# A change to a kernel

A Trainium2 kernel in raw Bass. Each change is traced through the code before it is run; then its result is given, and at the end why.

## The inputs

From the reference program:

~~~python
kernel_name = 'mk_vit_tower_cls_d1_tok_img1024_r4_28602a'
~~~

The reference program's inputs, by name, type and shape:

~~~text
x: float32 [8, 512, 256, 4]
cls_tok: float32 [1, 1, 256]
L0_tok_weight: float32 [256, 4]
L0_tok_weighted_sum: float32 [256, 256]
L0_attn_WQ: float32 [256, 256]
L0_attn_WK: float32 [256, 256]
L0_attn_WV: float32 [256, 256]
L0_attn_WO: float32 [256, 256]
L0_ffn_router_w: float32 [256, 8]
L0_ffn_router_b: float32 [8]
L0_ffn_w1: float32 [8, 256, 64]
L0_ffn_w2: float32 [8, 64, 1024]
L0_ffn_lin2_w: float32 [1024, 256]
L0_ffn_lin2_b: float32 [256]
~~~

## The kernel

This version passes the check below. Parts that the changes do not touch are left out, as marked.

~~~python
from contextlib import ExitStack
import concourse.bass as bass
from concourse import mybir
ALU = mybir.AluOpType
ACT = mybir.ActivationFunctionType
AX_X = mybir.AxisListType.X
F32 = mybir.dt.float32
F32R = mybir.dt.float32r
BF16 = mybir.dt.bfloat16
P = 128
B, S, IN, DD = 8, 512, 256, 4
D, NH, DK = 256, 16, 16
NE, RK, F = 8, 64, 1024
NT = S // P
KX = IN * DD // P
HT = D // P
NC = NE * RK // P
NF = F // P
# ... lines 19 to 21 left out
Q_PART = (0, 0, 1, 1, 0, 2)
K_PART = (0, 1, 0, 1, 2, 0)
STACK = DK * len(Q_PART)
MAX_UNITS = [(qt, h, n) for qt, n in ((0, 4), (1, 2), (2, 1), (3, 1)) for h in range(0, NH, n)]
EXP_UNITS = [[(j, 1) for j in range(4)], [(j, 1) for j in range(4)], [(0, 2), (2, 2)], [(0, 4)]]
N_EXP = 4 * sum(len(u) for u in EXP_UNITS)
S_TAIL = [("wo", 0), ("wo", 2), ("cls",), ("lt",), ("w1", 0), ("w1", 1), ("w1", 2)]
S_CLS, S_MAX = S_TAIL.index(("cls",)), len(S_TAIL)
S_MT = S_MAX + len(MAX_UNITS)
S_EXP = S_MT + 1
# ... lines 32 to 37 stand in the diff
UP_USES = [("zt1", 0), ("zt1", 1), ("qk", 0)]
def tail_uses(new, tiles):
    def filler(*uses):
        return list(uses) if new else []
    if tiles < NT:
        return filler(("qk", 1), ("qk", 2)) + [("att", 0), ("att", 1)] + filler(("qk", 3)) + [("wo", 0)] + filler(
            ("v", 0), ("v", 2)) + [("zt2", 0), ("zt2", 1), ("lt",), ("w1", 0), ("rt",), ("tt", 0)]
    out = filler(("qk", 1)) + [("bt", 3), ("att", 1)] + filler(("qk", 2), ("qk", 3), ("v", 0), ("v", 2)) + [("zt2", 0), ("zt2", 1)]
# ... lines 46 to 68 left out
assert BODY_USES % SLOTS == 0 and S_USES % SLOTS == 0
S_MISSING = [sum(n != S_CLS and n % SLOTS == i for n in range(S_MAX)) for i in range(SLOTS)]
OFFSET = {"pro": {u: n for n, u in enumerate(PRO_ORDER)},
          "body": {u: n + len(PRO_ORDER) for n, u in enumerate(BODY_ORDER)},
          "last": {u: n + len(PRO_ORDER) for n, u in enumerate(LAST_ORDER)},
          "end": {u: n + len(PRO_ORDER) + len(LAST_ORDER) - BODY_USES for n, u in enumerate(W2_USES)}}
def wait(eng, sem, value):
    if isinstance(value, int) and value <= 0:
        return
    eng.wait_ge(sem, value)
def first(b):
    return isinstance(b, int) and b == 0
def brought_up(nb):
    return ("pro", 0) if first(nb) else ("body", nb - 1)
def tail_of(b):
    if isinstance(b, int):
        return ("pro", 0) if b == 0 else ("body", b - 1) if b < B else ("last", B - 1)
    return ("body", b - 1)
# ... lines 87 to 89 left out
class Steps:
    def __init__(self, eng, sem):
        self.eng, self.sem, self.base, self.n = eng, sem, 0, 0
    def __call__(self, ins):
        self.n += 1
        ins.then_inc(self.sem, 1)
        self.eng.wait_ge(self.sem, self.base + self.n)
# ... lines 97 to 99 left out
    def end(self, turns, per):
        assert self.n == per, (self.n, per)
        self.base, self.n = 0, self.start + turns * per
def build(nc, x, cls_tok, weight, wsum, WQ, WK, WV, WO, rw, rb, w1, w2, lw, lb, out):
    ctx = ExitStack()
    with ctx:
        def sb(name, shape, dt=F32):
            return ctx.enter_context(nc.sbuf_tensor(name, shape, dt))
        def sem(name):
            return ctx.enter_context(nc.semaphore(name))
# ... lines 110 to 117 left out
        scratch = nc.dram_tensor("qk_parts", (3, 4 * P, S), BF16, kind="Internal").ap()
# ... lines 119 to 122 left out
        headmask = sb("headmask", [P, HT, NH])
        lower = sb("lower", [P, NE, NE], BF16)
        minus_half = sb("minus_half", [P, NT])
        select = sb("select", [P, NH], BF16)
# ... lines 127 to 133 left out
        w2_hi, w2_lo = sb("w2_hi", [P, NC, F], F32R), sb("w2_lo", [P, NC, F], F32R)
        lw_hi, lw_lo = sb("lw_hi", [P, NF, D], F32R), sb("lw_lo", [P, NF, D], F32R)
        bias = sb("bias", [P, D])
        vcls = sb("vcls", [P, NH, DK + 1])
        kc = sb("kc", [P, HT])
        kblk = sb("kblk", [P, HT, NH])
        z, tm, xin = overlay([("z", [P, NT, D], F32), ("tm", [P, 2, NE * RK], F32)], [("xin", [P, 2, IN * DD], F32)])
        parts, zT_hi, xT_hi, xT_lo = overlay([("parts", [P, 3, 4, S], BF16), ("zT_hi", [P, HT, S], F32R)],
# ... lines 142 to 144 left out
        x1 = sb("x1", [P, NT, D])
        zT_lo = sb("zT_lo", [P, HT, S], F32R)
# ... lines 147 to 151 left out
        w2_in, lw_in, qs, ks = overlay([("w2_in", [P, NC, F], F32), ("lw_in", [P, NF, D], F32)],
                                       [("qs", [P, NH, S], BF16), ("ks", [P, NH, S], BF16)])
        va = sb("va", [P, NT, NH, 2 * DK])
        cs = sb("cs", [P, NT, NH])
        top = sb("top", [P, NT, NH])
        mhl = sb("mhl", [P, NT, 2 * NH], BF16)
        msum = sb("msum", [P, NT, NH])
        mT, cmp1, cmp2 = overlay([("mT", [P, S], BF16)], [("cmp1", [P, NT, NE, NE], BF16), ("cmp2", [P, NT, NE, NE], BF16)])
        pcls = sb("pcls", [P, NT, NH])
        aT0 = sb("aT0", [P, S])
        aT1, ocls = overlay([("aT1", [P, S], F32)], [("ocls", [P, NT, NH, DK + 1], F32)])
        aT = (aT0, aT1)
        wtok, wq_in, wv_in, tT_hi, tT_lo, pt = overlay(
            [("wtok", [P, KX, D], F32), ("wq_in", [P, HT, 2 * D], F32), ("wv_in", [P, HT, D], F32)],
            [("tT_hi", [P, NC, S], F32R), ("tT_lo", [P, NC, S], F32R)], [("pt", [P, 2, 4, S], F32)])
        wsT, ws_sb, spread, wrep, spread4, w_sb, wT, g, g_hi, g_lo, ot, at, qT = overlay(
# ... lines 168 to 172 left out
            [("g", [P, 2, S], F32), ("g_hi", [P, 2, S], F32R), ("g_lo", [P, 2, S], F32R)],
            [("ot", [P, 2, S], F32), ("at", [P, NT, D], F32), ("qT", [P, HT, S], F32)])
        num = sb("num", [P, NT, 4, DK + 1])
        rden = sb("rden", [P, NT, 4])
        lgT = sb("lgT", [P, S])
# ... lines 178 to 183 left out
        s_full = [sem(f"s_full{i}") for i in range(SLOTS)]
        s_free = [sem(f"s_free{i}") for i in range(SLOTS)]
        d_full = [sem(f"d_full{i}") for i in range(SLOTS)]
        d_free = [sem(f"d_free{i}") for i in range(SLOTS)]
        tok_w, attn_w, cls_in, ffn_in, ffn_w, last_bias = (
            sem(n) for n in ("tok_w", "attn_w", "cls_in", "ffn_in", "ffn_w", "last_bias"))
        x_full = [sem(f"x_full{i}") for i in range(2)]
        consts = sem("consts")
        dve_step = sem("dve_step")
        identb_ready, stack_set, va_set = sem("identb_ready"), sem("stack_set"), sem("va_set")
        kblk_ready, vcls_ready = sem("kblk_ready"), sem("vcls_ready")
        hc_ready = sem("hc_ready")
        var_ready, rstd_ready = sem("var_ready"), sem("rstd_ready")
# ... lines 197 to 203 stand in the diff
        pv_used = sem("pv_used")
        pv_full, ot_ready = sem("pv_full"), sem("ot_ready")
        num_ready, at_ready = sem("num_ready"), sem("at_ready")
        bias_added = sem("bias_added")
        wq_hi_ready, wv_hi_ready, attn_split = sem("wq_hi_ready"), sem("wv_hi_ready"), sem("attn_split")
        wtok_ready, wtok_hi_ready = sem("wtok_ready"), sem("wtok_hi_ready")
        w2_hi_ready, lw_hi_ready, ffn_split = sem("w2_hi_ready"), sem("lw_hi_ready"), sem("ffn_split")
        tT_hi_ready = sem("tT_hi_ready")
        g_hi_ready, g_lo_ready = sem("g_hi_ready"), sem("g_lo_ready")
        lexp = sem("lexp")
        g_used = sem("g_used")
        lin_full, out_ready, out_stored = sem("lin_full"), sem("out_ready"), sem("out_stored")
        def d_at(part, name, b):
            if part in ("body", "last") and name in S_TAIL:
# ... lines 218 to 221 left out
        def s_at(n, b):
            i, k = n % SLOTS, n // SLOTS
            if not first(b) or n >= S_MAX:
# ... lines 225 to 244 left out
        def _(sp):
            def load_x(b, t):
                if t >= 2:
                    written(sp, brought_up(b)[0], ("xt", t - 2, 1), brought_up(b)[1])
                elif not first(b):
                    part, turn_ = tail_of(b - 1)
                    written(sp, part, ("tt", 0 if part == "pro" else NT - 1), turn_)
                sp.dma_start(xin[:, t % 2, :], x[b, t * P:(t + 1) * P, :]).then_inc(x_full[t % 2], 16)
            def stack(b):
# ... lines 254 to 271 stand in the diff
            sp.dma_start(ws_sb[:, :, :], wsum.rearrange("(a p) i -> p a i", p=P)).then_inc(tok_w, 16)
            sp.dma_start(w_sb[:, :, :], weight.rearrange("(a p) d -> p a d", p=P)).then_inc(tok_w, 16)
            sp.dma_start(hc[:, 0, :], cls_tok[0].broadcast_to([P, D])).then_inc(cls_in, 16)
            load_x(0, 0)
            load_x(0, 1)
            sp.dma_start(wq_in[:, :, 0:D], WQ.rearrange("(k p) n -> p k n", p=P)).then_inc(attn_w, 16)
            sp.dma_start(wq_in[:, :, D:2 * D], WK.rearrange("(k p) n -> p k n", p=P)).then_inc(attn_w, 16)
            sp.dma_start(wv_in[:, :, :], WV.rearrange("(k p) n -> p k n", p=P)).then_inc(attn_w, 16)
            sp.dma_start(wo[:, :, :], WO.rearrange("(k p) n -> p k n", p=P)).then_inc(attn_w, 16)
            sp.dma_start(rw_sb[:, :, :], rw.rearrange("(k p) n -> p k n", p=P)).then_inc(ffn_in, 16)
            sp.dma_start(rb_sb[:, :], rb.rearrange("(a n) -> a n", a=1).broadcast_to([P, NE])).then_inc(ffn_in, 16)
            for k in range(HT):
                sp.dma_start(w1_sb[:, k, :].rearrange("p (e r) -> p e r", r=RK),
                             w1[:, k * P:(k + 1) * P, :].rearrange("e p r -> p e r")).then_inc(ffn_in, 16)
            sp.dma_start(bias[:, :], lb.rearrange("(a n) -> a n", a=1).broadcast_to([P, D])).then_inc(last_bias, 16)
            load_x(0, 2)
            load_x(0, 3)
            sp.dma_start(w2_in[:, :, :], w2.rearrange("e r f -> (e r) f").rearrange("(c p) f -> p c f", p=P)).then_inc(ffn_w, 16)
            sp.dma_start(lw_in[:, :, :], lw.rearrange("(c p) n -> p c n", p=P)).then_inc(ffn_w, 16)
            stack(0)
            def turn(b, new=True):
# ... lines 293 to 295 left out
                if first(b):
                    sp.wait_ge(out_ready, 1)
                    sp.dma_start(out[:, 0, :], x1[0:B, 0, :]).then_inc(out_stored, 16)
# ... lines 299 to 305 left out
            with sp.Fori(1, B - 1) as b:
                turn(b)
            turn(B - 1, False)
            store(B - 1)
            sp.wait_ge(out_stored, 16 * (B + 1))
        @block.gpsimd
        def _(pool):
            G = nc.gpsimd
            step = Steps(pool, consts)
# ... lines 315 to 321 stand in the diff
                                 pattern=[[P, 4], [1, P]], channel_multiplier=-4))
            step(G.affine_select(out=spread[:, :, :], in_=spread[:, :, :], compare_op=ALU.is_ge, fill=0.0, base=3,
                            pattern=[[-P, 4], [-1, P]], channel_multiplier=4))
# ... lines 325 to 330 stand in the diff
            step(G.affine_select(out=headmask[:, :, :], in_=headmask[:, :, :], compare_op=ALU.is_ge, fill=0.0, base=DK - 1,
                            pattern=[[-P, HT], [DK, NH]], channel_multiplier=-1))
            step(G.memset(maskq[:, :], 0.0))
            step(G.memset(maskk[:, :], 0.0))
            step(G.affine_select(out=maskq[:, :], in_=maskq[:, :], compare_op=ALU.is_ge, fill=MASKED, base=0,
                            pattern=[[-1, P]], channel_multiplier=1))
            step(G.affine_select(out=maskk[:, :], in_=maskk[:, :], compare_op=ALU.is_ge, fill=MASKED, base=0,
                            pattern=[[1, P]], channel_multiplier=-1))
            step(G.memset(lower[:, :, :], 1.0))
            step(G.affine_select(out=lower[:, :, :], in_=lower[:, :, :], compare_op=ALU.is_gt, fill=0.0, base=0,
                            pattern=[[1, NE], [-1, NE]], channel_multiplier=0))
            sel = select[STACK:P, :]
            step(G.memset(sel, 0.0))
            step(G.affine_select(out=sel, in_=sel, compare_op=ALU.not_equal, fill=-1.0, base=0,
                                 pattern=[[-1, NH]], channel_multiplier=1))
            step(G.affine_select(out=sel, in_=sel, compare_op=ALU.not_equal, fill=-1.0, base=-NH,
                            pattern=[[-1, NH]], channel_multiplier=1))
            assert step.n == CONSTS
            def rsqrt(n, tiles):
                pool.wait_ge(var_ready, n + 1)
                G.tensor_tensor(rstd[:, 0:tiles], veps[:, 0:tiles], minus_half[:, 0:tiles], ALU.pow).then_inc(rstd_ready, 1)
            def third_parts(b, tiles):
# ... lines 353 to 359 stand in the diff
                if first(b):
                    pool.wait_ge(vcls_ready, 2)
                wait(pool, num_ready, 4 * b)
                G.tensor_tensor(ocls[:, :, :, :],
                                pcls[:, :, :].rearrange("p t (h a) -> p t h a", a=1).broadcast_to([P, NT, NH, DK + 1]),
                                vcls[:, :, :].rearrange("p (a h) d -> p a h d", a=1).broadcast_to([P, NT, NH, DK + 1]),
                                ALU.mult).then_inc(ocls_ready, 1)
            def add_bias(part, b, j, tiles):
                pool.wait_ge(z_ready, 2 * b + 5 if part == "body" else {"pro": 3, "last": 2 * B + 2}[part])
                if tiles == NT:
                    pool.wait_ge(z_late_ready, b + 1)
                if first(j):
                    pool.wait_ge(last_bias, 16)
                G.tensor_tensor(x1[:, 0:tiles, :], x1[:, 0:tiles, :],
                                bias[:, :].rearrange("p (a d) -> p a d", a=1).broadcast_to([P, tiles, D]),
                                ALU.add).then_inc(bias_added, 1)
            rsqrt(0, 1)
            rsqrt(1, NT)
            third_parts(0, (0, 1))
# ... lines 379 to 384 stand in the diff
                    rsqrt(2 * b + 3, NT)
                    third_parts(b + 1, (0, 1))
                rsqrt(2 * b + 4 if new else 2 * b + 3, NT)
                if new:
                    third_parts(b + 1, (2, 3))
                add_bias(part, b, b + 1, NT)
            turn("body", 0)
            with pool.Fori(1, B - 1) as b:
                turn("body", b)
            turn("last", B - 1, False)
        @block.scalar
        def _(act):
            A = nc.scalar
            def copy(part, name, b, dst, src):
                ps, free = written(act, part, name, b)
# ... lines 400 to 411 stand in the diff
                copy(part, ("v", t), b, va[:, t:t + 2, :, 0:DK], lambda ps: ps[:, :].rearrange("p (t h d) -> p t h d", t=2, d=DK))
            def tT_tile(part, b, t):
                ps, free = written(act, part, ("tt", t), b)
                A.activation(tT_hi[:, :, t * P:(t + 1) * P], ps[:, :].rearrange("p (c n) -> p c n", c=NC),
                             ACT.Copy).then_inc(tT_hi_ready, 1)
            def tail(part, b, nb, new, tiles):
                if part != "pro":
                    copy(part, ("att", 0), b, aT[0][:, :], lambda ps: ps[:, :])
# ... lines 420 to 436 stand in the diff
                    v_tiles(part, b, 0)
                if tiles == NT:
                    act.wait_ge(shift_ready, b + 1)
                    for t in (2, 3):
                        ins = A.activation(z[:, t, :], x1[:, t, :], ACT.Identity, scale=rstd[:, t:t + 1], bias=shift[:, t:t + 1])
                    ins.then_inc(z_late_ready, 1)
# ... lines 443 to 449 stand in the diff
                for t in range(tiles):
                    tT_tile(part, b, t)
            def gelus(part, b, n):
                for f in range(NF):
                    if f < 2:
                        wait(act, lin_full, b)
                    else:
# ... lines 457 to 461 left out
            def exps(b, c):
                q, kt = (c - 2) // NT, (c - 2) % NT
                if kt == NT - 1:
                    wait(act, pv_full, 4 * b + q + 1)
                else:
                    wait(act, pv_used, (CHUNKS - 4) * b + (NT - 1) * q + kt + 1)
                n = S - P * (c % NT)
                for u, j, w in units_of(c):
                    ps, free = scored(act, u, b)
                    A.activation(pt[:, c % 2, j:j + w, 0:n], ps[:, 0:w * n].rearrange("p (h n) -> p h n", h=w),
                                 ACT.Exp, scale=DK ** -0.5).then_inc(free, 1)
            def copy_h(b):
                part, turn_ = tail_of(b)
                taken(act, part, ("wo", 0 if first(b) else NT - 2), turn_)
                A.activation(hc[:, :, :], hn[:, :, :], ACT.Copy).then_inc(hc_ready, 1)
            def turn(part, b, n, new=True):
# ... lines 478 to 480 left out
                wait(act, ocls_ready, b)
                A.activation(pcls[:, :, :], cs[:, :, :], ACT.Exp, scale=DK ** -0.5).then_inc(pcls_ready, 1)
# ... lines 483 to 495 left out
            copy("pro", ("cv",), 0, vcls[:, :, 0:DK], lambda ps: ps[:, 0:D].rearrange("p (h d) -> p h d", d=DK))
# ... lines 497 to 500 left out
            for c in range(NC):
# ... lines 502 to 504 left out
            turn("body", 0, P)
            with act.Fori(1, B - 1) as b:
                turn("body", b, S)
            turn("last", B - 1, S, False)
            gelus("end", B, S)
        @block.vector
        def _(dve):
            V = nc.vector
            step = Steps(dve, dve_step)
            def layer_norm(n, src, tiles, shared=False, dst=z, meanwhile=lambda: None):
                even, odd = stats[:, 0:tiles, 0:3], stats[:, 0:tiles, 3:6]
                mean, dif, var = mv[:, 0, 0:tiles], mv[:, 1, 0:tiles], mv[:, 2, 0:tiles]
                V.tensor_tensor(mean, even[:, :, 1], odd[:, :, 1], ALU.add)
                V.tensor_tensor(dif, even[:, :, 1], odd[:, :, 1], ALU.subtract)
                step(V.tensor_tensor(var, even[:, :, 2], odd[:, :, 2], ALU.add))
                V.tensor_scalar(mean, mean, 0.5, None, ALU.mult)
                V.tensor_scalar(var, var, 1.0 / D, EPS, ALU.mult, ALU.add)
                step(V.scalar_tensor_tensor(out=dif, in0=dif, scalar=0.25, in1=dif, op0=ALU.mult, op1=ALU.mult))
                V.tensor_tensor(veps[:, 0:tiles], var, dif, ALU.add).then_inc(var_ready, 1)
                meanwhile()
                dve.wait_ge(rstd_ready, n + 1)
                if shared:
                    V.scalar_tensor_tensor(out=shift[:, :], in0=mean, scalar=-1.0, in1=rstd[:, :], op0=ALU.mult,
                                           op1=ALU.mult).then_inc(shift_ready, 1)
                for t in range(2 if shared else tiles):
                    ins = V.tensor_scalar(dst[:, t, :], src[:, t, :], mv[:, 0, t:t + 1], rstd[:, t:t + 1], ALU.subtract, ALU.mult)
                ins.then_inc(z_ready, 1)
            def copy(part, name, b, dst, src):
                ps, free = written(dve, part, name, b)
                V.tensor_copy(dst, src(ps)).then_inc(free, 1)
            def split_copy(part, name, b, high, low):
                ps, free = written(dve, part, name, b)
                step(V.tensor_copy(high, ps[:, :]))
# ... lines 538 to 544 stand in the diff
                if part != "pro" and t == 0:
                    dve.wait_ge(hc_ready, b + 1)
                copy(part, ("tok", t), b, hn[:, t, :], lambda ps: ps[:, 0:D])
                taken(dve, part, ("tok", t), b)
                step(V.bn_stats(stats[:, t, :], hn[:, t, :]))
            def split(part, b, nb, j):
                dve.wait_ge(first_ready, 4 * nb + j + 1)
                wait(dve, third_ready, 4 * nb + j - 1)
                ps, free = written(dve, part, ("qk", j), b)
                V.tensor_tensor(rest[:, j % 2, :], ps[:, :], parts[:, 0, j, :], ALU.subtract).then_inc(free, 1)
# ... lines 555 to 560 left out
            def normalise(part, b, q):
# ... lines 562 to 565 left out
                wait(dve, at_ready, 4 * b + q)
                V.tensor_tensor(num[:, :, :, :], group[:, :, :, 0:DK + 1], ocls[:, :, 4 * q:4 * q + 4, :], ALU.add).then_inc(free, 1)
                taken(dve, part, ("bt", q), b)
                V.reciprocal(rden[:, :, :], num[:, :, :, DK]).then_inc(num_ready, 1)
                dve.wait_ge(num_ready, 4 * b + q + 1)
                o = at[:, :, 4 * DK * q:4 * DK * (q + 1)].rearrange("p t (h d) -> p t h d", h=4)
                r = rden[:, :, :].rearrange("p t (h a) -> p t h a", a=1).broadcast_to([P, NT, 4, DK])
                V.tensor_tensor(o, num[:, :, :, 0:DK], r, ALU.mult).then_inc(at_ready, 1)
            def router(part, b, j, tiles):
# ... lines 575 to 577 left out
                def over_experts(a):
                    return a[:, 0:tiles].rearrange("p (t a) -> p t a", a=1).broadcast_to([P, tiles, NE])
                bias_lg = rb_sb[:, :].rearrange("p (a e) -> p a e", a=1).broadcast_to([P, tiles, NE])
                if first(j):
# ... lines 582 to 586 left out
                other = own_lg.rearrange("p t (a j) -> p t a j", a=1).broadcast_to(shape)
                own = own_lg.rearrange("p t (e a) -> p t e a", a=1).broadcast_to(shape)
                low = lower[:, :, :].rearrange("p (a e) j -> p a e j", a=1).broadcast_to(shape)
# ... lines 590 to 601 left out
            def tT_rest(part, b, j, t):
                dve.wait_ge(tT_hi_ready, 1 if part == "pro" else 4 * j - 2 + t)
                ps, free = written(dve, part, ("tt", t), b)
                cols = slice(t * P, (t + 1) * P)
                V.tensor_tensor(tT_lo[:, :, cols], ps[:, :].rearrange("p (c n) -> p c n", c=NC), tT_hi[:, :, cols].bitcast(F32),
# ... lines 607 to 610 left out
            def take_cls(nb):
                wait(dve, pcls_ready, nb)
                ps, free = scored(dve, S_CLS, nb)
                V.tensor_copy(cs[:, :, :], ps[:, 0:NT * NH].rearrange("p (t h) -> p t h", h=NH)).then_inc(free, 1)
            def w2_rest(c):
                dve.wait_ge(w2_hi_ready, c + 1)
                V.tensor_tensor(w2_lo[:, c, :], w2_in[:, c, :], w2_hi[:, c, :].bitcast(F32), ALU.subtract)
            def lw_rest():
                dve.wait_ge(lw_hi_ready, 1)
                V.tensor_tensor(lw_lo[:, :, :], lw_in[:, :, :], lw_hi[:, :, :].bitcast(F32), ALU.subtract).then_inc(ffn_split, 1)
            def tail(part, b, j, new, tiles):
                if tiles == NT:
                    take_group(b, 3)
                if new:
                    split(part, b, j, 0)
                if tiles == NT:
                    normalise(part, b, 3)
# ... lines 628 to 640 stand in the diff
                    if part != "pro" and t == 0:
                        dve.wait_ge(hc_ready, b + 1)
                        dve.wait_ge(out_stored, 16 * j)
                    ps, free = written(dve, part, ("wo", t), b)
                    V.tensor_tensor(x1[:, t:t + w, :], ps[:, 0:w * D].rearrange("p (t d) -> p t d", t=w), hc[:, t:t + w, :],
                                    ALU.add).then_inc(free, 1)
                    taken(dve, part, ("wo", t), b)
                    for i in range(t, t + w):
# ... lines 649 to 655 stand in the diff
                    dve.wait_ge(third_ready, 4 * j + 4)
                router(part, b, j, tiles)
                for t in range(tiles):
                    if t >= 2:
                        written(dve, part, ("tt", t - 2), b)
                    ps, free = written(dve, part, ("w1", t), b)
                    V.tensor_tensor(tm[:, t % 2, :].rearrange("p (e r) -> p e r", r=RK), ps[:, :].rearrange("p (e r) -> p e r", r=RK),
                                    mw[:, t, :].rearrange("p (e a) -> p e a", a=1).broadcast_to([P, NE, RK]), ALU.mult).then_inc(free, 1)
# ... lines 664 to 667 left out
            def finish(b, tiles):
                dve.wait_ge(lin_full, b + 1)
                dve.wait_ge(bias_added, b + 1)
                for t in range(tiles):
                    V.tensor_tensor(x1[:, t, :], bank[3 + t // 2][:, D * (t % 2):D * (t % 2 + 1)], x1[:, t, :], ALU.add).then_inc(out_ready, 1)
            def maxima(b, tiles):
# ... lines 674 to 681 left out
                hi, lo = mhl[:, :, 0:NH], mhl[:, :, NH:2 * NH]
# ... lines 683 to 688 left out
            def max_rows(b):
                ps, free = scored(dve, S_MT, b)
                V.tensor_copy(mT[STACK:P, :], ps[STACK:P, :]).then_inc(free, 1)
                score_taken(dve, S_MT, b)
            def spread_rows(q):
                V.tensor_copy(qs[STACK:P, 4 * q:4 * q + 4, :],
                              mT[STACK:P, :].rearrange("p (a t) -> p a t", a=1).broadcast_to([P - STACK, 4, S])).then_inc(qs_max, 1)
            def turn(part, b, tiles, new=True):
# ... lines 697 to 714 left out
                for q in range(4):
# ... lines 716 to 719 left out
                    if new and q + 2 == NT:
                        layer_norm(2 * b + 3, hn, NT)
                    if new and q + 1 == NT:
                        take_z(part, b)
                    if q:
                        normalise(part, b, q - 1)
                    if new and q + 2 < NT:
# ... lines 727 to 733 stand in the diff
            layer_norm(0, hc, 1, dst=x1)
            V.memset(lgT[:, :], 0.0)
            V.memset(va[:, :, :, DK:DK + 1], 1.0)
            V.memset(va[:, :, :, DK + 1:2 * DK], 0.0).then_inc(va_set, 1)
            V.memset(vcls[:, :, DK:DK + 1], 1.0).then_inc(vcls_ready, 1)
            taken(dve, "pro", ("wrep",), 0)
            for k in range(KX):
                ps, free = written(dve, "pro", ("wtok", k), 0)
# ... lines 742 to 747 stand in the diff
            ins.then_inc(kblk_ready, 1)
            taken(dve, "pro", ("cv",), 0)
            V.tensor_copy(at[:, 0, :].rearrange("p (h d) -> p h d", d=DK), vcls[:, :, 0:DK]).then_inc(vcls_ready, 1)
            dve.wait_ge(wq_hi_ready, 1)
            V.tensor_tensor(wq_lo[:, :, :], wq_in[:, :, :], wq_hi[:, :, :].bitcast(F32), ALU.subtract)
            dve.wait_ge(wv_hi_ready, 1)
            V.tensor_tensor(wv_lo[:, :, :], wv_in[:, :, :], wv_hi[:, :, :].bitcast(F32), ALU.subtract).then_inc(attn_split, 1)
            for t in range(NT):
                take_x("pro", 0, t, 0)
                take_x("pro", 0, t, 1)
                if t:
                    take_h("pro", 0, t - 1)
# ... lines 760 to 768 stand in the diff
            with dve.Fori(1, B - 1) as b:
                step.loop(b - 1, per)
                turn("body", b, NT)
            step.end(B - 2, per)
            turn("last", B - 1, NT, False)
            for f in range(NF):
                g_rest(B, f, S)
            finish(B, NT)
        @block.tensor
        def _(pe):
            T = nc.tensor
            def d_bank(part, name, b):
                ps, full, free, k = d_at(part, name, b)
                wait(pe, free, k)
                return ps, full
            def s_bank(n, b):
                ps, full, free, k = s_at(n, b)
                wait(pe, free, k)
# ... lines 787 to 812 left out
            def xt(part, b, t, half):
                nb = 0 if part == "pro" else b + 1
                if half == 0:
                    pe.wait_ge(x_full[t % 2], 32 * nb + 16 * (t // 2) + 16)
# ... lines 817 to 886 left out
            def weighted(part, b, t):
                taken(pe, part, ("w1", t), b)
                ps, full = d_bank(part, ("tt", t), b)
                for c in range(NC):
                    ins = T.transpose(ps[:, c * P:(c + 1) * P], tm[:, t % 2, c * P:(c + 1) * P], ident[:, :])
                ins.then_inc(full, 1)
            def tail(part, b, new, tiles):
# ... lines 894 to 921 left out
                pe.wait_ge(z_ready, 2 * b + 5 if part == "body" else {"pro": 3, "last": 2 * B + 2}[part])
# ... lines 923 to 945 left out
            def ffn_mid(part, b, f, n, between=lambda: None):
                if f == 0 and first(b):
                    pe.wait_ge(ffn_split, 1)
                ps, full = d_bank(part, ("w2", f), b)
                width = n // 2 if f == 0 and n == S else n
                for t0 in range(0, n, width):
# ... lines 952 to 954 left out
                    for c in range(NC):
                        for p, (w, act) in enumerate(((w2_hi, tT_hi), (w2_hi, tT_lo), (w2_lo, tT_hi))):
                            ins = T.matmul(ps[:, t0:t0 + width], w[:, c, f * P:(f + 1) * P], act[:, c, t0:t0 + width],
                                           start=(c == 0 and p == 0), stop=(c == NC - 1 and p == 2), skip_group_check=True)
                        if c < NC - 1:
# ... lines 960 to 962 left out
            def ffn_out(part, b, f, n, between=lambda: None):
                pe.wait_ge(g_lo_ready, NF * b + f + 1)
                if f == 0:
                    wait(pe, ot_ready, 4 * b)
# ... lines 967 to 975 left out
            def cls_scores(nb, part, b):
                taken(pe, part, ("qk", 1), b)
                if first(nb):
                    pe.wait_ge(kblk_ready, 1)
                ps, full = s_bank(S_CLS, nb)
                for qt in range(NT):
                    for ht in range(HT):
                        ins = T.matmul(ps[:, qt * NH:(qt + 1) * NH], qT[:, ht, qt * P:(qt + 1) * P], kblk[:, ht, :],
# ... lines 984 to 987 left out
            def max_unit(b, i):
# ... lines 989 to 991 left out
                if i == 0:
                    pe.wait_ge(scr_r, 2 * len(Q_PART) * 16 * (b + 1))
                for j in range(w):
                    T.matmul(ps[:, j * n:(j + 1) * n], qs[0:STACK, h0 + j, qt * P:(qt + 1) * P], ks[0:STACK, h0 + j, 0:n],
# ... lines 996 to 999 left out
            def turn_maxima(b):
                pe.wait_ge(mhl_ready, b + 1)
                ps, full = s_bank(S_MT, b)
                for t in range(NT):
                    ins = T.matmul(ps[STACK:P, t * P:(t + 1) * P], mhl[:, t, :], identb[:, :], start=True, stop=True)
                ins.then_inc(full, 1)
            def exp_unit(b, c, u, j, w):
                kt, n = c % NT, S - P * (c % NT)
                ps, full = s_bank(u, b)
                for i in range(w):
                    h = 4 * (c // NT) + j + i
                    T.matmul(ps[:, i * n:(i + 1) * n], ks[:, h, kt * P:(kt + 1) * P], qs[:, h, kt * P:S],
# ... lines 1012 to 1014 left out
            def values(b, c):
                q, kt = c // NT, c % NT
                n = S - P * kt
                for u, _, _ in units_of(c):
                    score_taken(pe, u, b)
                if kt == 0:
                    if q < 2:
                        pe.wait_ge(out_ready, 4 * b + 1)
                    else:
                        pe.wait_ge(ot_ready, 4 * b + q - 1)
                for j in range(4):
                    ins = T.matmul(bank[3 + q % 2][32 * j:32 * j + 32, P * kt:S], va[:, kt, 4 * q + j, :], pt[:, c % 2, j, 0:n],
                                   start=(kt == 0), stop=(kt == NT - 1), skip_group_check=True)
# ... lines 1028 to 1033 stand in the diff
                back_step = (lambda: back(part, b, q - 1)) if q else nothing
                before = (lambda: values(b, c - 1)) if q else nothing
                x_step = [lambda i=i: xt(part, b, q + 2, i) for i in range(2)] if new and q + 2 < NT else [nothing] * 2
                first_half = (lambda: attention_half(part, b, 0)) if q + 1 == 4 else nothing
                up = bring_up(part, b) if new and q + 1 == NT else [nothing] * 3
                for item in (
                        units[0][0], tok_step[0], units[0][1], before, units[0][2], tok_step[1], up[0], units[0][3], tok_step[2], up[1],
                        units[1][0], units[1][1], lambda: values(b, c), tok_step[3], units[1][2], back_step,
# ... lines 1042 to 1044 left out
            def turn(part, b, n, new=True):
# ... lines 1046 to 1063 left out
                if new:
                    xt(part, b, 1, 0)
                    xt(part, b, 1, 1)
                ffn_out(part, b, NF - 1, n)
                if new:
                    for i in range(4):
                        tok(part, b, 0, i)
# ... lines 1071 to 1078 stand in the diff
                for a in range(HT):
                    ins = T.transpose(ps[:, a * P:(a + 1) * P], ws_sb[:, a, i * P:(i + 1) * P], ident[:, :])
                ins.then_inc(full, 1)
            ps, full = d_bank("pro", ("wt",), 0)
# ... lines 1083 to 1088 stand in the diff
            both("pro", "ws", 0)
            for k in range(KX):
                ps, full = d_bank("pro", ("wtok", k), 0)
                T.matmul(ps[:, 0:D], spread[:, k % 4, :], wsT[:, k // 4, :], start=True, stop=True).then_inc(full, 1)
            pe.wait_ge(z_ready, 1)
            transpose_tiles("pro", "czt", 0, x1, 1)
            both("pro", "czt", 0)
# ... lines 1096 to 1106 left out
                for half in range(2):
                    xt("pro", 0, t, half)
                if t:
                    for i in range(4):
                        tok("pro", 0, t - 1, i)
            for i in range(4):
                tok("pro", 0, NT - 1, i)
# ... lines 1114 to 1120 stand in the diff
            turn("last", B - 1, S, False)
            for f in range(NF):
                ffn_mid("end", B, f, S)
                if f:
                    ffn_out("end", B, f - 1, S)
            ffn_out("end", B, NF - 1, S)
INPUTS = ["x", "cls_tok", "L0_tok_weight", "L0_tok_weighted_sum", "L0_attn_WQ", "L0_attn_WK", "L0_attn_WV", "L0_attn_WO",
          "L0_ffn_router_w", "L0_ffn_router_b", "L0_ffn_w1", "L0_ffn_w2", "L0_ffn_lin2_w", "L0_ffn_lin2_b"]
def kernel(**inputs):
# ... lines 1130 to 1134 left out
    for name in INPUTS:
        a = np.ascontiguousarray(inputs[name])
        if name == "x":
            a = a.reshape(B, S, IN * DD)
        arrays["in_" + name] = a
        args.append(nc.dram_tensor("in_" + name, a.shape, mybir.dt.from_np(a.dtype), kind="ExternalInput").ap())
    args.append(nc.dram_tensor("out_h", (B, S + 1, D), F32, kind="ExternalOutput").ap())
# ... lines 1142 to 1144 left out
~~~

## The check

Each version is built for the chip and then run in the instruction-level simulator with its race detector on. The run must end, and the outputs must be finite and agree with the reference within bounds. A version can fail by a data race, a semaphore race, a deadlock, NaN or inf, wrong values, a read of memory that it has not written, or a refusal by the build. The simulator fills memory that was never written with NaN and refuses most reads of bytes that still belong to an earlier tile.

## Change 1, to the kernel above

~~~diff
--- before.py
+++ after.py
@@ -32,6 +32,7 @@
 S_USES = S_EXP + N_EXP
 MAX_FROM = 1
 SLOTS = 3
+IDENT_CONSTS, SPREAD_CONSTS = 2, 7
 CONSTS = 20
 def tok_uses(t):
     return [("xt", t, 0), ("xt", t, 1), ("tok", t)]
@@ -197,7 +198,8 @@
         z_ready = sem("z_ready")
         shift_ready, z_late_ready = sem("shift_ready"), sem("z_late_ready")
         first_ready, second_ready, third_ready = sem("first_ready"), sem("second_ready"), sem("third_ready")
-        scr_w, scr_r = sem("scr_w"), sem("scr_r")
+        scr_w = [sem(f"scr_w{p}") for p in range(3)]
+        scr_r = sem("scr_r")
         mhl_ready, cs_ready, pcls_ready, ocls_ready = (
             sem(n) for n in ("mhl_ready", "cs_ready", "pcls_ready", "ocls_ready"))
         qs_max = sem("qs_max")
@@ -254,18 +256,19 @@
                 wait(sp, scr_r, 2 * len(Q_PART) * 16 * b)
                 for p, ready in enumerate((first_ready, second_ready, third_ready)):
                     sp.wait_ge(ready, 4 * b + 4)
-                    sp.dma_start(scratch[p].rearrange("(a r) t -> r a t", r=P), parts[:, p, :, :]).then_inc(scr_w, 16)
+                    sp.dma_start(scratch[p].rearrange("(a r) t -> r a t", r=P), parts[:, p, :, :]).then_inc(scr_w[p], 16)
                 if first(b):
                     sp.wait_ge(ffn_split, 1)
                 else:
                     scored(sp, S_USES - 1, b - 1)
-                sp.wait_ge(scr_w, 3 * 16 * b + 48)
-                for j in range(len(Q_PART)):
-                    rows = slice(DK * j, DK * j + DK)
-                    q_part = scratch[Q_PART[j]][0:2 * P].rearrange("(h d) t -> d h t", d=DK)
-                    k_part = scratch[K_PART[j]][2 * P:4 * P].rearrange("(h d) t -> d h t", d=DK)
-                    sp.dma_start(qs[rows, :, :], q_part).then_inc(scr_r, 16)
-                    sp.dma_start(ks[rows, :, :], k_part).then_inc(scr_r, 16)
+                for p in range(3):
+                    sp.wait_ge(scr_w[p], 16 * b + 16)
+                    for j in range(len(Q_PART)):
+                        rows = slice(DK * j, DK * j + DK)
+                        if Q_PART[j] == p:
+                            sp.dma_start(qs[rows, :, :], scratch[p][0:2 * P].rearrange("(h d) t -> d h t", d=DK)).then_inc(scr_r, 16)
+                        if K_PART[j] == p:
+                            sp.dma_start(ks[rows, :, :], scratch[p][2 * P:4 * P].rearrange("(h d) t -> d h t", d=DK)).then_inc(scr_r, 16)
             def store(b):
                 sp.wait_ge(out_ready, 4 * b + 5)
                 sp.dma_start(out[b, 1:, :].rearrange("(t p) d -> p t d", p=P), x1[:, :, :]).then_inc(out_stored, 16)
@@ -315,7 +318,6 @@
             step(G.memset(ident[:, :], 0.0))
             step(G.affine_select(out=ident[:, :], in_=ident[:, :], compare_op=ALU.not_equal, fill=1.0, base=0,
                             pattern=[[-1, P]], channel_multiplier=1))
-            step(G.memset(minus_half[:, :], -0.5))
             step(G.memset(spread[:, :, :], 1.0))
             step(G.memset(spread4[:, :], 0.0))
             step(G.affine_select(out=spread[:, :, :], in_=spread[:, :, :], compare_op=ALU.is_ge, fill=0.0, base=0,
@@ -325,6 +327,8 @@
             by_d = spread4[:, :].rearrange("d (i k) -> d i k", k=DD)
             step(G.affine_select(out=by_d, in_=by_d, compare_op=ALU.not_equal, fill=1.0, base=0,
                             pattern=[[0, P // DD], [-1, DD]], channel_multiplier=1))
+            assert step.n == SPREAD_CONSTS
+            step(G.memset(minus_half[:, :], -0.5))
             step(G.memset(headmask[:, :, :], 1.0))
             step(G.affine_select(out=headmask[:, :, :], in_=headmask[:, :, :], compare_op=ALU.is_ge, fill=0.0, base=0,
                                  pattern=[[P, HT], [-DK, NH]], channel_multiplier=1))
@@ -353,7 +357,7 @@
                 for j in tiles:
                     pool.wait_ge(second_ready, 4 * b + j + 1)
                     if j == 0:
-                        wait(pool, scr_w, 48 * b)
+                        wait(pool, scr_w[2], 16 * b)
                     G.tensor_tensor(parts[:, 2, j, :], rest[:, j % 2, :], parts[:, 1, j, :], ALU.subtract).then_inc(third_ready, 1)
             def cls_values(b):
                 pool.wait_ge(pcls_ready, b + 1)
@@ -379,6 +383,10 @@
             rsqrt(2, 1)
             third_parts(0, (2, 3))
             add_bias("pro", 0, 0, 1)
+            pool.wait_ge(ffn_split, 1)
+            pool.wait_ge(bias_added, 1)
+            G.tensor_copy(ks[STACK:P, :, :], select[STACK:P, :].rearrange("p (h a) -> p h a", a=1).broadcast_to([P - STACK, NH, S])).then_inc(stack_set, 1)
+            pool.wait_ge(stack_set, 1)
             def turn(part, b, new=True):
                 cls_values(b)
                 if new:
@@ -400,12 +408,14 @@
                 A.activation(dst, src(ps), ACT.Copy).then_inc(free, 1)
             def first_part(part, b, nb, i):
                 if i == 0:
-                    wait(act, scr_w, 48 * nb)
+                    wait(act, scr_w[0], 16 * nb)
                 ps, free = written(act, part, ("qk", i), b)
                 if i < HT:
                     A.activation(qT[:, i, :], ps[:, :], ACT.Copy)
                 A.activation(parts[:, 0, i, :], ps[:, :], ACT.Copy).then_inc(first_ready, 1)
-            def second_part(part, b, i):
+            def second_part(part, b, nb, i):
+                if i == 0:
+                    wait(act, scr_w[1], 16 * nb)
                 taken(act, part, ("qk", i), b)
                 A.activation(parts[:, 1, i, :], rest[:, i % 2, :], ACT.Copy).then_inc(second_ready, 1)
             def v_tiles(part, b, t):
@@ -420,17 +430,17 @@
                 if new:
                     first_part(part, b, nb, 0)
                     first_part(part, b, nb, 1)
-                    second_part(part, b, 0)
+                    second_part(part, b, nb, 0)
                 if part != "pro":
                     copy(part, ("att", 1), b, aT[1][:, :], lambda ps: ps[:, :])
                 if new:
-                    second_part(part, b, 1)
+                    second_part(part, b, nb, 1)
                     first_part(part, b, nb, 2)
                 if part == "pro":
                     for ht in range(HT):
                         copy(part, ("att", ht), b, aT[ht][:, 0:P], lambda ps: ps[:, 0:P])
                 if new:
-                    second_part(part, b, 2)
+                    second_part(part, b, nb, 2)
                     first_part(part, b, nb, 3)
                     if part == "pro":
                         act.wait_ge(va_set, 1)
@@ -443,7 +453,7 @@
                 copy(part, ("zt2", 0), b, aT[0][:, 0:tiles * P], lambda ps: ps[:, 0:tiles * P])
                 if new:
                     v_tiles(part, b, 2)
-                    second_part(part, b, 3)
+                    second_part(part, b, nb, 3)
                 copy(part, ("lt",), b, lgT[0:NE, 0:tiles * P], lambda ps: ps[0:NE, 0:tiles * P])
                 taken(act, part, ("rt",), b)
                 A.activation(lg[:, 1, 0:tiles, :], lg[:, 1, 0:tiles, :], ACT.Exp).then_inc(lexp, 1)
@@ -538,7 +548,8 @@
                 V.tensor_tensor(low, ps[:, :], high.bitcast(F32), ALU.subtract).then_inc(free, 1)
             def take_x(part, b, t, half):
                 if part != "pro" and (t, half) == (0, 0):
-                    dve.wait_ge(scr_w, 48 * b + 48)
+                    for stored in scr_w:
+                        dve.wait_ge(stored, 16 * b + 16)
                 i = 2 * (t % 2) + half
                 split_copy(part, ("xt", t, half), b, xT_hi[:, i, :], xT_lo[:, i, :])
             def take_h(part, b, t):
@@ -628,13 +639,11 @@
                 if new:
                     split(part, b, j, 1)
                 if part == "pro":
-                    w2_rest(0)
-                    w2_rest(1)
+                    w2_rest(3)
                 if new:
                     split(part, b, j, 2)
                 if part == "pro":
-                    w2_rest(2)
-                    w2_rest(3)
+                    split(part, b, j, 3)
                     lw_rest()
                 for t in range(0, tiles, 2):
                     w = min(2, tiles)
@@ -649,7 +658,7 @@
                         ins = V.bn_stats(stats[:, i, :], x1[:, i, :])
                     step(ins)
                 n = {"pro": 2, "last": 2 * B + 1}[part] if part != "body" else 2 * b + 4
-                layer_norm(n, x1, tiles, tiles == NT, meanwhile=lambda: split(part, b, j, 3) if new else None)
+                layer_norm(n, x1, tiles, tiles == NT, meanwhile=lambda: split(part, b, j, 3) if part == "body" else None)
                 copy(part, ("zt2", 1), b, aT[1][:, 0:tiles * P], lambda ps: ps[:, 0:tiles * P])
                 if new:
                     take_cls(j)
@@ -727,7 +736,7 @@
                         take_x(part, b, q + 2, 0)
                         take_x(part, b, q + 2, 1)
                 tail(part, b, b + 1, new, NT)
-            dve.wait_ge(consts, CONSTS)
+            dve.wait_ge(consts, IDENT_CONSTS)
             V.tensor_copy(identb[:, :], ident[:, :]).then_inc(identb_ready, 1)
             dve.wait_ge(cls_in, 16)
             step(V.bn_stats(stats[:, 0, :], hc[:, 0, :]))
@@ -742,6 +751,7 @@
                 V.tensor_tensor(wtok[:, k, :], ps[:, 0:D], wrep[:, :], ALU.mult).then_inc(wtok_ready, 1)
                 dve.wait_ge(wtok_hi_ready, k + 1)
                 V.tensor_tensor(wtok_lo[:, k, :], wtok[:, k, :], wtok_hi[:, k, :].bitcast(F32), ALU.subtract).then_inc(free, 1)
+            dve.wait_ge(consts, CONSTS)
             taken(dve, "pro", ("ck",), 0)
             for ht in range(HT):
                 ins = V.tensor_scalar(kblk[:, ht, :], headmask[:, ht, :], kc[:, ht:ht + 1], None, ALU.mult)
@@ -760,9 +770,9 @@
             take_h("pro", 0, NT - 1)
             layer_norm(1, hn, NT)
             take_z("pro", 0)
+            for c in range(NC - 1):
+                w2_rest(c)
             tail("pro", 0, 0, True, 1)
-            dve.wait_ge(ffn_split, 1)
-            V.tensor_copy(ks[STACK:P, :, :], select[STACK:P, :].rearrange("p (h a) -> p h a", a=1).broadcast_to([P - STACK, NH, S])).then_inc(stack_set, 1)
             before = step.n
             turn("body", 0, 1)
             per = step.n - before
@@ -1028,6 +1038,8 @@
                 ins.then_inc(pv_full if kt == NT - 1 else pv_used, 1)
             def attend_group(part, b, q, new):
                 c = NT * q
+                if first(b) and q == 0:
+                    pe.wait_ge(stack_set, 1)
                 pe.wait_ge(qs_max, 4 * b + q + 1)
                 units = [[lambda c=c, u=u: exp_unit(b, c, *u) for u in units_of(c)] for c in range(c, c + NT)]
                 tok_step = [lambda i=i: tok(part, b, q + 1, i) for i in range(4)] if new and q + 1 < NT else [nothing] * 4
@@ -1071,8 +1083,7 @@
                 for q in range(4):
                     attend_group(part, b, q, new)
                 tail(part, b, new, NT)
-            pe.wait_ge(consts, CONSTS)
-            pe.wait_ge(identb_ready, 1)
+            pe.wait_ge(consts, IDENT_CONSTS)
             pe.wait_ge(tok_w, 32)
             for i in range(HT):
                 ps, full = d_bank("pro", ("ws", i), 0)
@@ -1083,6 +1094,7 @@
             for a in range(HT):
                 ins = T.transpose(ps[0:DD, a * P:(a + 1) * P], w_sb[:, a, :], ident[:, :])
             ins.then_inc(full, 1)
+            pe.wait_ge(consts, SPREAD_CONSTS)
             taken(pe, "pro", ("wt",), 0)
             ps, full = d_bank("pro", ("wrep",), 0)
             T.matmul(ps[:, 0:D], spread4[:, :], wT[:, :], start=True, stop=True).then_inc(full, 1)
@@ -1114,7 +1126,8 @@
             for stage in bring_up("pro", 0):
                 stage()
             tail("pro", 0, True, 1)
-            pe.wait_ge(stack_set, 1)
+            pe.wait_ge(consts, CONSTS)
+            pe.wait_ge(identb_ready, 1)
             turn("body", 0, P)
             with pe.Fori(1, B - 1) as b:
                 turn("body", b, S)
~~~

### Trace

1. Hunks in order.
   - New constants IDENT_CONSTS=2 and SPREAD_CONSTS=7.
   - `scr_w` becomes a list of three semaphores.
   - `stack` waits per part and groups its twelve reloads of qs and ks by part.
   - On Pool, the `minus_half` memset moves below the spread constants.
   - `third_parts` waits on `scr_w[2]`.
   - Pool takes over the fill of ks[96:128].
   - ACT: `first_part` waits on `scr_w[0]`; `second_part` gains `nb` and a wait on `scr_w[1]`.
   - DVE: `take_x` waits on all three.
   - DVE prologue tail: w2_rest(0..2) move ahead of it, w2_rest(3) stays, split 3 moves ahead of `lw_rest`, and `meanwhile` runs split 3 only for "body".
   - DVE waits on 2 constants first and on 20 before kblk. Its old ks fill is gone.
   - PE waits on `stack_set` in `attend_group`, and on consts at 2, 7 and later 20 with `identb_ready`.

2. Constant counts. The Pool steps are ident 1, 2; spread 3; spread4 4; two spread selects 5, 6; by_d 7. The assert of 7 holds. Then minus_half 8, headmask 9 to 11, maskq and maskk memsets 12, 13, their selects 14, 15, lower 16, 17, sel 18 to 20. `assert step.n == CONSTS` holds. Each step waits on its own increment, so values 2 and 7 can only mean the first 2 and first 7 instructions.

3. Does any reader get a constant too early? The DVE's first use is `V.tensor_copy(identb, ident)`, covered by 2. headmask is read in the kblk loop after `dve.wait_ge(consts, CONSTS)`; lower is read in the router, later still. minus_half is read only by `rsqrt` on Pool, after every step. On PE, the ws and w_sb transposes read ident (2). The spread4 matmul and the later spread matmuls follow the wait for 7. identb appears in `turn_maxima`, reached from `turn`, after the late waits. The mask operands of the score units fall in omitted lines, but `max_unit` and `exp_unit` belong to the turn, after 20. Closed on the printed lines.

4. scr_w values. Batch b adds 16 to each of three semaphores, 48 in total as before. SP waits `scr_w[p] >= 16*b + 16` before reading scratch[p]. For b=0 that is 16, for b=4 it is 80, for b=7 it is 128. Only one store per semaphore is in flight, because SP waits for it before the next batch's store. The Trainium skill's DMA page warns about two in-flight DMAs sharing a semaphore; splitting removes the sharing between the parts.

5. Reload grouping. Q_PART gives p=0: j 0, 1, 4; p=1: 2, 3; p=2: 5. K_PART gives p=0: 0, 2, 5; p=1: 1, 3; p=2: 4. That is six plus six loads, each row block once, so scr_r gains 192, matching `2 * len(Q_PART) * 16 * (b + 1)` on PE. The next `wait(sp, scr_r, 192*b)` still protects scratch. The earlier wait on the last score use still precedes every write to qs and ks.

6. Does a writer overtake a store of parts? ACT writes parts[:,0] after `scr_w[0] >= 16*nb`, and parts[:,1] after `second_part` i==0 waits for `scr_w[1]`. Pool writes parts[:,2] after `scr_w[2]`. Each plane waits for exactly its own store. i==0 is the first call of every tail, so i=1..3 follow on the same queue. xT shares bytes with parts, and `take_x` waits for all three. All callers of `second_part` pass four arguments.

7. Can w2_rest(0..2) ahead of the tail hang? They need `w2_hi_ready`. The ACT lines that make w2_hi are omitted. In the old order, ACT's tail needed split 2, which DVE ran after w2_rest(0) and w2_rest(1). Later ACT's ("zt2", 0) needed z from DVE, issued after w2_rest(3) and `lw_rest`. Neither ACT's printed tail nor Pool's printed prologue makes w2_hi or lw_hi, so both must come before ACT's pro tail. Any ACT wait ahead of them can then concern only bring-up work, which DVE still does before w2_rest. NC=4, so indices 0..3 are each handled once.

8. Can the early split 3 hang? It waits for `first_ready >= 4` and `third_ready >= 2`. Pool's `third_parts(0, (0, 1))` precedes rsqrt(2), so 2 is reached without layer norm 2. The use order is qk1, qk2, att0, att1, qk3, wo0. With three slots qk3 follows qk2 in its slot, and split 2 has freed that. ACT's first_part(3) comes after the att copies and second_part(2), which needs split 2 only. The att inputs come from the vcls copy made earlier. No edge leads back to `lw_rest` or wo. No cycle.

9. Is rest overwritten? Split 3 writes rest[:,1], last written by split 1. Its readers are second_part(1) and Pool j=1; `third_ready >= 2` implies both. Split 2 uses rest[:,0] after `third_ready >= 1`. second_part(3) and Pool j=3 read rest[:,1] later, with no printed writer between. ACT's read of the qk3 bank is over by `first_ready`, so there is no bank conflict with DVE. Split 3 is not run twice: `part == "body"` excludes "pro", and "last" had new=False before.

10. Step bookkeeping. Split and w2_rest contain no `step`, and `before = step.n` follows the pro tail. `per` is unchanged.

11. Pool's ks fill. ks is the second 16 KiB of an overlay over w2_in (16 KiB) and lw_in (8 KiB), so its bytes cover lw_in. Readers of lw_in are ACT (implied by `lw_hi_ready`) and `lw_rest`, whose completion raises `ffn_split`. Pool waits for `ffn_split >= 1`. SP's loads write partitions 0..95 and Pool writes 96..127: disjoint. Both operands are SBUF bf16 over 32 partitions starting at 96, and Pool touches no PSUM. `select` was completed by waited steps. The skill's GPSIMD page warns about reads across cores; here each core reads partitions it wrote itself, and the waits exist anyway.

12. Can Pool hang there? `bias_added >= 1` comes from its own add_bias just above. `ffn_split` comes from DVE before the layer norm that add_bias already needed. `stack_set` is its own increment. None blocks.

13. Does PE read ks rows 96..127 too soon? `max_unit` reads `ks[0:STACK, ...]` only. `exp_unit` reads all partitions, but is built inside `attend_group`, whose b=0, q=0 call waits for `stack_set` first. Later turns follow on the same queue. Does anything else depend on the old early wait? The va memsets remain ordered by DVE, `ffn_split`, Pool, `stack_set`. w2_lo is covered by `ffn_split` in `ffn_mid`. tT_lo at b=0 relies on a wait in omitted lines 952 to 954; later turns need such a wait too, since `stack_set` is raised only once. No fault shows in print.

14. DVE's removed wait on `ffn_split` protected only the removed copy. `spread_rows` writes qs bytes over w2_in, read by the same engine before `ffn_split`, with many self-waits between; ACT's reads are ordered by `w2_hi_ready`.

15. Weighing: no certain fault found. The riskiest new access is Pool's write of ks over lw_in, closed by `pool.wait_ge(ffn_split, 1)` before and `pe.wait_ge(stack_set, 1)` after. The remaining risk lies in omitted lines that might have leaned on the early `stack_set` wait. The forecast is a pass.

Verdict before the run: it passes the check (chance of passing: 86 in 100).

### Result

The version passed the check.

## Why change 1 passed

A near version failed with a data race:

~~~text
RaceCondition: Serialization hazard (Pool instruction with Q7 core 6 reading SBUF partitions 96-111 then Pool instruction with Q7 core 0 reading SBUF partitions 96-111): the earlier instruction is Pool instruction #33 and engine Pool is only synchronized with Pool instructions through #30 when the current instruction issues; two Q7 cores both reading, or both writing, the same 16 SBUF partitions at the same time can corrupt data and hang the Pool engine (seen on trn2 hardware). Make the Pool engine wait for the earlier instruction's completion before it issues the current one.
Earlier instruction:
[cut]
~~~

From that version to this one (the hunks that bear on the fault; 9 others are left out):

~~~diff
--- before.py
+++ after.py
@@ -384,5 +385,7 @@
             add_bias("pro", 0, 0, 1)
             pool.wait_ge(ffn_split, 1)
+            pool.wait_ge(bias_added, 1)
             G.tensor_copy(ks[STACK:P, :, :], select[STACK:P, :].rearrange("p (h a) -> p h a", a=1).broadcast_to([P - STACK, NH, S])).then_inc(stack_set, 1)
+            pool.wait_ge(stack_set, 1)
             def turn(part, b, new=True):
                 cls_values(b)
~~~

The weak spot is Pool's new `G.tensor_copy(ks[STACK:P, :, :], ...)`. STACK is 16 * 6 = 96, so its operands start at partition 96 and Q7 core 0 serves 96-111. The `add_bias` just before it runs on all 128 partitions, where core 6 serves 96-111. `pool.wait_ge(bias_added, 1)` holds the copy until that add has completed. `pool.wait_ge(stack_set, 1)` after the copy does the same for the reverse change, into `cls_values`, which runs on 128 partitions again.

The near version had `pool.wait_ge(ffn_split, 1)` alone; DVE raises `ffn_split`, which says nothing of the add. Its message, core 6 reading and then core 0 reading 96-111, fits a full-width instruction followed by this copy. Instruction #33 is likely the `add_bias`, since the message does not name it. The version with only the first wait was not run.

The deciding rule comes from the message: two cores may not both read, or both write, the same 16 partitions at once. The Trainium skill's GPSIMD page supports the base of it: consecutive Pool instructions are not a barrier between cores. In the kernel before the change DVE made this copy, so Pool had no such change of start there; its `sel` steps were each waited on.

The trace in hindsight. The forecast was right. Steps 11 to 13 decided it, but they did not reach the real risk. Step 11 tested only whether a core reads what another wrote, and closed with "the waits exist anyway". Step 12 asked only whether `bias_added` and `stack_set` could block. Neither saw that two cores reading the same partitions is itself a hazard, or that these two waits prevent it. Step 15 named `ffn_split` and PE's wait as the closing lines.

The counts 2, 7 and 20, the 192 increments and the 16 KiB sizes recount correctly. Steps 3, 7 and 13 leaned on omitted lines. The pass settles in the simulator the doubts over w2_hi and the early `stack_set` wait, not on a chip.

To carry over. When a Pool instruction with operands starting at a partition other than 0 is placed beside full-width Pool instructions, check for a completion wait on both sides, even where they share no tensor or only read the same partitions.
